# A change to a kernel

A Trainium2 kernel in raw Bass for eight cores. Each change is traced through the code before it is run; then its result is given, and at the end why.

## The reference

~~~python
import numpy as np
import jax
import jax.numpy as jnp
def _softmax(x, axis=-1):
    return jax.nn.softmax(x, axis=axis)
def _gelu(x):
    return jax.nn.gelu(x, approximate=True)
def _silu(x):
    return jax.nn.silu(x)
def _sigmoid(x):
    return jax.nn.sigmoid(x)
def _layernorm(x, axis=-1, eps=1e-5):
    m = jnp.mean(x, axis=axis, keepdims=True)
    v = jnp.var(x, axis=axis, keepdims=True)
    return (x - m) / jnp.sqrt(v + eps)
def _scatter_add(tgt, idx, src, axis=0):
    return tgt.at[idx].add(src)
def _segment_sum(src, seg, n):
    return jax.ops.segment_sum(src, seg, n)
kernel_name = 'mk_seq_preln_d1_jaxref_2048_46e308'
def setup_inputs(seed: int = 0):
    np.random.seed(seed)
    _w = jnp.asarray
    def _L0_attn_setup():
        import jax, jax.numpy as jnp
        import numpy as np
        from jax import lax
        B, N, D = (4, 4096, 2048)
        E = 128
        H = D // E
        CHUNK = 64
        EPS = 1e-06
        def rmsnorm(x, w):
            var = jnp.mean(jnp.square(x), axis=-1, keepdims=True)
            return x * lax.rsqrt(var + EPS) * w
        def chunked_gla(q, v, log_f):
            b, n, h, e = q.shape
            nc = n // CHUNK
            k = 1.0 - jnp.exp(log_f)
            def to_chunks(t):
                return t.reshape(b, nc, CHUNK, h, e).transpose(1, 0, 2, 3, 4)
            qs, ks_, vs, lfs = map(to_chunks, (q, k, v, log_f))
            A = jnp.cumsum(lfs, axis=2)
            mask = jnp.tril(jnp.ones((CHUNK, CHUNK), dtype=bool))
            def step(S, xs):
                qc, kc, vc, Ac = xs
                q_dec = qc * jnp.exp(Ac)
                k_dec = kc * jnp.exp(-Ac)
                scores = jnp.einsum('bthe,bshe->bhts', q_dec, k_dec)
                scores = jnp.where(mask[None, None], scores, 0.0)
                o_intra = jnp.einsum('bhts,bshe->bthe', scores, vc)
                o_inter = jnp.einsum('bthe,bhef->bthf', q_dec, S)
                A_last = Ac[:, -1]
                k_rem = kc * jnp.exp(A_last[:, None] - Ac)
                S_new = jnp.exp(A_last)[..., None] * S + jnp.einsum('bthe,bthf->bhef', k_rem, vc)
                return (S_new, o_intra + o_inter)
            S0 = jnp.zeros((b, h, e, e), dtype=q.dtype)
            _, o = lax.scan(step, S0, (qs, ks_, vs, A))
            return o.transpose(1, 0, 2, 3, 4).reshape(b, n, h, e)
        key = jax.random.key(seed)
        ks = jax.random.split(key, 6)
        std = 0.02
        x = jax.random.normal(ks[0], (B, N, D), dtype=jnp.float32)
        Wq = jax.random.normal(ks[1], (D, D), dtype=jnp.float32) * std
        Wk = jax.random.normal(ks[2], (D, D), dtype=jnp.float32) * std
        Wv = jax.random.normal(ks[3], (D, D), dtype=jnp.float32) * std
        Wo = jax.random.normal(ks[4], (D, D), dtype=jnp.float32) * std
        norm_w = jnp.ones((D,), dtype=jnp.float32)
        return {'x': x, 'Wq': Wq, 'Wk': Wk, 'Wv': Wv, 'Wo': Wo, 'norm_w': norm_w}
    _L0_attn_in = _L0_attn_setup()
    def _L0_ffn_setup():
        import jax, jax.numpy as jnp
        import numpy as np
        B, S, DIM = (2, 2048, 2048)
        INTER = 1024
        E = 8
        K = 2
        N_SHARED = 1
        ROUTE_SCALE = 1.0
        key = jax.random.key(seed)
        ks = jax.random.split(key, 8)
        s_in = 1.0 / np.sqrt(DIM)
        s_hid = 1.0 / np.sqrt(INTER)
        return {'x': jax.random.normal(ks[0], (B, S, DIM), dtype=jnp.float32), 'gate_w': jax.random.normal(ks[1], (E, DIM), dtype=jnp.float32) * s_in, 'w1': jax.random.normal(ks[2], (E, INTER, DIM), dtype=jnp.float32) * s_in, 'w2': jax.random.normal(ks[3], (E, DIM, INTER), dtype=jnp.float32) * s_hid, 'w3': jax.random.normal(ks[4], (E, INTER, DIM), dtype=jnp.float32) * s_in, 'ws1': jax.random.normal(ks[5], (N_SHARED * INTER, DIM), dtype=jnp.float32) * s_in, 'ws2': jax.random.normal(ks[6], (DIM, N_SHARED * INTER), dtype=jnp.float32) * s_hid, 'ws3': jax.random.normal(ks[7], (N_SHARED * INTER, DIM), dtype=jnp.float32) * s_in}
    _L0_ffn_in = _L0_ffn_setup()
    _d = {
        "L0_attn_x": _L0_attn_in["x"],
        "L0_attn_Wq": _L0_attn_in["Wq"],
        "L0_attn_Wk": _L0_attn_in["Wk"],
        "L0_attn_Wv": _L0_attn_in["Wv"],
        "L0_attn_Wo": _L0_attn_in["Wo"],
        "L0_attn_norm_w": _L0_attn_in["norm_w"],
        "L0_ffn_gate_w": _L0_ffn_in["gate_w"],
        "L0_ffn_w1": _L0_ffn_in["w1"],
        "L0_ffn_w2": _L0_ffn_in["w2"],
        "L0_ffn_w3": _L0_ffn_in["w3"],
        "L0_ffn_ws1": _L0_ffn_in["ws1"],
        "L0_ffn_ws2": _L0_ffn_in["ws2"],
        "L0_ffn_ws3": _L0_ffn_in["ws3"],
    }
    _x0 = _d["L0_attn_x"]
    _d["L0_attn_x"] = jax.random.normal(jax.random.fold_in(jax.random.key(seed), 1), (4, 4096, 2048), dtype=_x0.dtype)
    del _x0
    return _d
def reference(L0_attn_x, L0_attn_Wq, L0_attn_Wk, L0_attn_Wv, L0_attn_Wo, L0_attn_norm_w, L0_ffn_gate_w, L0_ffn_w1, L0_ffn_w2, L0_ffn_w3, L0_ffn_ws1, L0_ffn_ws2, L0_ffn_ws3):
    def _L0_attn_ref(x, Wq, Wk, Wv, Wo, norm_w):
        import jax, jax.numpy as jnp
        import numpy as np
        from jax import lax
        B, N, D = (4, 4096, 2048)
        E = 128
        H = D // E
        CHUNK = 64
        EPS = 1e-06
        def rmsnorm(x, w):
            var = jnp.mean(jnp.square(x), axis=-1, keepdims=True)
            return x * lax.rsqrt(var + EPS) * w
        def chunked_gla(q, v, log_f):
            b, n, h, e = q.shape
            nc = n // CHUNK
            k = 1.0 - jnp.exp(log_f)
            def to_chunks(t):
                return t.reshape(b, nc, CHUNK, h, e).transpose(1, 0, 2, 3, 4)
            qs, ks_, vs, lfs = map(to_chunks, (q, k, v, log_f))
            A = jnp.cumsum(lfs, axis=2)
            mask = jnp.tril(jnp.ones((CHUNK, CHUNK), dtype=bool))
            def step(S, xs):
                qc, kc, vc, Ac = xs
                q_dec = qc * jnp.exp(Ac)
                k_dec = kc * jnp.exp(-Ac)
                scores = jnp.einsum('bthe,bshe->bhts', q_dec, k_dec)
                scores = jnp.where(mask[None, None], scores, 0.0)
                o_intra = jnp.einsum('bhts,bshe->bthe', scores, vc)
                o_inter = jnp.einsum('bthe,bhef->bthf', q_dec, S)
                A_last = Ac[:, -1]
                k_rem = kc * jnp.exp(A_last[:, None] - Ac)
                S_new = jnp.exp(A_last)[..., None] * S + jnp.einsum('bthe,bthf->bhef', k_rem, vc)
                return (S_new, o_intra + o_inter)
            S0 = jnp.zeros((b, h, e, e), dtype=q.dtype)
            _, o = lax.scan(step, S0, (qs, ks_, vs, A))
            return o.transpose(1, 0, 2, 3, 4).reshape(b, n, h, e)
        b, n, d = x.shape
        q = jax.nn.silu(x @ Wq.T)
        f = jax.nn.sigmoid(x @ Wk.T)
        log_f = jax.nn.log_sigmoid(f)
        v = x @ Wv.T
        q, v, log_f = (t.reshape(b, n, H, E) for t in (q, v, log_f))
        o = chunked_gla(q, v, log_f)
        o = o.reshape(b, n, d)
        o = rmsnorm(o, norm_w)
        return o @ Wo.T
    def _L0_ffn_ref(x, gate_w, w1, w2, w3, ws1, ws2, ws3):
        import jax, jax.numpy as jnp
        import numpy as np
        B, S, DIM = (2, 2048, 2048)
        INTER = 1024
        E = 8
        K = 2
        N_SHARED = 1
        ROUTE_SCALE = 1.0
        shape = x.shape
        xf = x.reshape(-1, DIM)
        scores = jax.nn.softmax(xf @ gate_w.T, axis=-1)
        weights, idx = jax.lax.top_k(scores, K)
        weights = weights * ROUTE_SCALE
        h = jnp.einsum('td,eid->eti', xf, w1)
        g = jax.nn.silu(h) * jnp.einsum('td,eid->eti', xf, w3)
        eo = jnp.einsum('eti,edi->etd', g, w2)
        comb = jnp.einsum('tke,tk->te', jax.nn.one_hot(idx, E, dtype=xf.dtype), weights)
        y = jnp.einsum('etd,te->td', eo, comb)
        z = jax.nn.silu(xf @ ws1.T) * (xf @ ws3.T) @ ws2.T
        return (y + z).reshape(shape)
    x = L0_attn_x
    x = x + _L0_attn_ref(_layernorm(x, axis=-1), L0_attn_Wq, L0_attn_Wk, L0_attn_Wv, L0_attn_Wo, L0_attn_norm_w)
    x = x + _L0_ffn_ref(_layernorm(x, axis=-1), L0_ffn_gate_w, L0_ffn_w1, L0_ffn_w2, L0_ffn_w3, L0_ffn_ws1, L0_ffn_ws2, L0_ffn_ws3)
    return x
~~~

## The kernel

This version passes the check below. Parts that the changes do not touch are left out, as marked.

~~~python
import numpy as np
import concourse.bass as bass
import concourse.mybir as mybir
from concourse.bass_utils import run_bass_kernel_spmd
from concourse.alu_op_type import AluOpType as OP
F32 = mybir.dt.float32
BF16 = mybir.dt.bfloat16
I32 = mybir.dt.int32
U32 = mybir.dt.uint32
AF = mybir.ActivationFunctionType
AX = mybir.AxisListType
D = 2048
H = 16
TOK = 2048
PRE = 384
NG = 80
CAP = 640
NX = 8
SLOTS = NX * CAP
EPS_LN = 1e-5
EPS_RMS = 4e-6
FAR = 65536.0
SMALL = 2.0 ** -32
BACK = 2.0 ** 64
SB0 = 16512
BLOCKS = [(8, 8, [(0, 512), (512, 512)])]
BLOCKS += [(e, CAP // 128, [(0, 256), (256, CAP - 256)]) for e in range(NX)]
BLOCKS += [(8, 8, [(0, 512), (512, 512)])]
NB = len(BLOCKS)
WIDTHS = (256, 304, CAP - 256)
HN = {}
YN = {}
_h = _y = 0
for _b, (_e, _nt, _sp) in enumerate(BLOCKS):
    for _ic in range(8):
        for _s in range(len(_sp)):
            _h += 1
            HN[_b, _ic, _s] = _h
    for _t in range(_nt):
        for _d in range(4):
            _y += 1
            YN[_b, _t, _d] = _y
NRING = 18
NACC = 10
ABUF = [0, 1, 2, 3, 4, 0, 1, 2] + [3, 4, 0, 1, 2, 5] + [3, 4, 0, 1, 2, 5] + [6, 7, 8, 9]
AUSE = [ABUF[:_a].count(ABUF[_a]) for _a in range(24)]
MIXES = ((), (0,), (1, 2), (3,), (4, 5), (6,), (7, 8), (9,))
QH = [(g % 2, g // 2) for g in range(32)] + [(g // 16, g % 16) for g in range(32, NG)]
ON, PO, PH, TC = [], [], [], []
_at = {}
_on = _tc = 0
for _g, (_q, _h) in enumerate(QH):
    PO.append(_at.get("own"))
    PH.append(_at.get(_h))
    TC.append(_tc)
    _tc += 4 if _q else 3
    if _q:
        _on += 1
        _at["own"] = _g
    ON.append(_on)
    _at[_h] = _g
VU = [(0, 0), (1, 0)]
VAT = {}
for _g, (_q, _h) in enumerate(QH):
    _u = None
    if _q == 0 and _h % 2 == 1 and _h < 15:
        _u = (0, _h // 2 + 1)
    elif _q and _h % 2 == 0 and _h < 14:
        _u = (_q, _h // 2 + 1)
    elif 0 < _q < 4 and _h == 14:
        _u = (_q + 1, 0)
    if _u:
        VAT[_g] = _u
        VU.append(_u)
VN = {u: i for i, u in enumerate(VU)}
LEFT = (1, 2, 3, 4, 6)
LATE = ((1, 2), (3, 4), (6,))
def t_count(g, n):
    return TC[g] + n + 1
def own(g):
    return ON[g]
def w_index(g):
    return g // 2 if g < 32 else g - 16
def v_index(q, j):
    return j if q < 2 else (q - 1) * 8 + j
def wo_count(q, tt, dg):
    return (q - 1) * 16 + tt * 4 + dg + 1
def ln_index(q, i):
    return i if q == 0 else 3 + (q - 1) * 4 + i
class Kernel:
    def __init__(self):
        nc = self.nc = bass.Bass("TRN2", target_bir_lowering=False)
        din = lambda n, s: nc.dram_tensor(n, s, F32, kind="ExternalInput").ap()
# ... lines 94 to 104 left out
        self.out = nc.dram_tensor("out", [TOK, D], F32, kind="ExternalOutput").ap()
        dint = lambda n, s, dt: nc.dram_tensor(n, s, dt, kind="Internal").ap()
        self.y1d = dint("y1d", [TOK, D], F32)
        self.x2d = dint("x2d", [16, 128, D], BF16)
        self.xs = dint("xs", [SLOTS, D], BF16)
        self.eo = dint("eo", [SLOTS, D], BF16)
        at = lambda n, s, dt, o: nc.alloc_sbuf_tensor_at(n, s, dt, offset=SB0 + o)
        self.xT = [at("xT%d" % i, [128, 16, 512], BF16, i * 16384) for i in range(2)]
# ... lines 113 to 116 left out
        self.y1 = [at("y1_%d" % i, [128, D], F32, 98304 + i * 8192) for i in range(2)]
        self.x2T = at("x2T", [128, D], BF16, 114688)
        self.ob = at("ob", [128, 16, 512], BF16, 118784)
        o = 135168
# ... lines 121 to 173 left out
        self.g0 = [at("g0_%d" % i, [128, 8, 512], BF16, p) for i, p in enumerate((77824, 88064))]
        self.xg = [at("xg%d" % i, [128, 16, CAP], BF16, 20480 * i) for i in range(2)]
        self.xst = [at("xst%d" % i, [128, D], BF16, 40960 + 4096 * i) for i in range(5)]
        self.gb = at("gb", [128, 8, CAP], BF16, 77824)
        self.eos = [at("eos%d" % i, [128, D], BF16, 88064 + 4096 * i) for i in range(2)]
        self.sil = [at("sil%d" % i, [128, 512], BF16, 206464 + 1024 + 1024 * i) for i in range(2)]
# ... lines 180 to 200 left out
        self.ps = nc.alloc_psum_tensor("ps", [128, 8, 512], F32)
# ... lines 202 to 214 left out
        self.d_x2 = sem("d_x2")
        self.d_zero = sem("d_zero")
        self.d_sc = [sem("d_sc%d" % i) for i in range(3)]
        self.d_s0x = [sem("d_s0x%d" % i) for i in range(2)]
# ... lines 219 to 225 left out
        self.p_iota = sem("p_iota")
        self.v_cst = sem("v_cst")
        self.v_tmp = sem("v_tmp")
        self.v_ag1 = sem("v_ag1")
# ... lines 230 to 232 left out
        self.a_ln = sem("a_ln")
        self.t_k = sem("t_k")
        self.t_q = sem("t_q")
        self.t_v = sem("t_v")
# ... lines 237 to 302 left out
    def part(self, t, off, dims):
        b = t[:, :]
        return bass.AP(tensor=b.tensor, offset=b.offset + off, ap=[list(b.ap[0])] + dims)
    def halves(self, t, off, step, nt):
        return self.part(t, off, [[65, nt], [step, 2], [1, 64]])
    def groups(self, t, off, nt):
        return self.part(t, off, [[520, 2], [65, nt], [1, 64]])
    def tiles(self, t, nt):
        return self.part(t, 0, [[128, nt], [64, 2], [1, 64]])
    def pbf(self, b):
        return self.ps[:, b, :].bitcast(BF16)
    def take(self, t, key, freed):
        r = len(self.free)
        if r >= 3:
            t.wait_ge(self.free[r - 3][0], self.free[r - 3][1])
        self.free.append(freed)
        self.bank[key] = r % 3
        return r % 3
    def take8(self, t, key, freed):
        r = len(self.free8)
        if r >= 8:
            t.wait_ge(self.free8[r - 8][0], self.free8[r - 8][1])
        elif self.first8[r]:
            t.wait_ge(self.first8[r][0], self.first8[r][1])
        self.free8.append(freed)
        b = (3, 4, 5, 6, 7, self.late[0], self.late[1], self.late[2])[r % 8]
        self.bank[key] = b
        return b
    def pe_ln(self, t, q, i, src):
        L = ln_index(q, i)
        t.wait_ge(self.v_xn1, L + 1)
        for hf in range(2):
            b = self.take(t, ("ln", L, hf), (self.a_ln, 2 * L + hf + 1))
            for k in range(8):
                ins = t.transpose(self.pbf(b)[:, k * 128:(k + 1) * 128],
                                  src[:, (8 * hf + k) * 128:(8 * hf + k + 1) * 128], self.iden[:, :])
            ins.then_inc(self.t_ln, 1)
    def x_of(self, q):
        return self.xT[q % 2] if q else self.xpT
    def v_of(self, q, j):
        return self.v[j % 2] if q else self.vp[j % 2]
    def pe_k(self, t, g):
        q, i = QH[g][0], w_index(g)
        w = 384 if q == 0 else 512
        t.wait_ge(self.d_wk[i % 2], 16 * (i // 2 + 1))
        t.wait_ge(self.a_ln, 2 * (ln_index(q, 3 if q else 2) + 1))
        b = self.take(t, ("k", g), (self.a_th1, g + 1))
        for k in range(16):
            ins = t.matmul(self.ps[:, b, 0:w], self.wk[i % 2][:, k * 128:(k + 1) * 128],
                           self.x_of(q)[:, k, 0:w], start=(k == 0), stop=(k == 15))
        ins.then_inc(self.t_k, 1)
    def pe_q(self, t, g, half):
        q, i = QH[g][0], w_index(g)
        if half == 0:
            t.wait_ge(self.d_wq[i % 2], 16 * (i // 2 + 1))
            self.take(t, ("q", g), (self.v_qt, own(g)))
        b = self.bank["q", g]
        for k in range(8 * half, 8 * half + 8):
            ins = t.matmul(self.ps[:, b, :], self.wq[i % 2][:, k * 128:(k + 1) * 128],
                           self.xT[q % 2][:, k, :], start=(k == 0), stop=(k == 15))
        if half:
            ins.then_inc(self.t_q, 1)
# ... lines 365 to 377 left out
    def pe_wo(self, t, q, tt, dg, f0=0, f1=16):
        if f0 == 0:
            t.wait_ge(self.d_wo, 256)
            t.wait_ge(self.a_sq, 16 * (q - 1) + f1)
            self.take(t, ("wo", q, tt, dg), (self.v_y1, wo_count(q, tt, dg)))
        b = self.bank["wo", q, tt, dg]
        for f in range(f0, f1):
            ins = t.matmul(self.ps[:, b, :], self.ob[:, f, tt * 128:(tt + 1) * 128],
                           self.wo[:, f, dg * 512:(dg + 1) * 512], start=(f == 0), stop=(f == 15))
        if f1 == 16:
            ins.then_inc(self.t_wo, 1)
    def pe_x2(self, t, n, take):
        t.wait_ge(self.v_xn2, n + 1)
        for hf in range(2):
            b = take(t, ("x2", n, hf), (self.a_x2, 2 * n + hf + 1))
            for k in range(8):
                ins = t.transpose(self.pbf(b)[:, k * 128:(k + 1) * 128],
                                  self.xn2[n % 3][:, (8 * hf + k) * 128:(8 * hf + k + 1) * 128],
                                  self.iden[:, :])
            ins.then_inc(self.t_x2, 1)
    def pe_gate(self, t, n, take):
        t.wait_ge(self.a_x2, 2 * n + 2)
        b = take(t, ("gate", n), (self.v_lg, n + 1))
        for k in range(16):
            ins = t.matmul(self.ps[:, b, 0:8], self.x2T[:, k * 128:(k + 1) * 128],
                           self.gw[:, k * 8:(k + 1) * 8], start=(k == 0), stop=(k == 15))
        ins.then_inc(self.t_gate, 1)
    def pe_rank(self, t, n, take):
        t.wait_ge(self.v_sel, n + 1)
        b = take(t, ("rank", n), (self.v_cnt, n + 1))
        t.matmul(self.ps[:, b, 0:8], self.tri[:, :], self.sel[:, :], start=True, stop=True)
        t.matmul(self.ps[:, b, 8:16], self.ones[:, :], self.sel[:, :],
                 start=True, stop=True).then_inc(self.t_rank, 1)
# ... lines 411 to 423 left out
    def pe_left(self, t, q, step, take):
        n0 = 4 * (q - 1)
        if step == 1:
            self.pe_gate(t, n0 + 2, take)
        elif step == 2:
            self.pe_x2(t, n0 + 3, take)
        elif step == 3:
            self.pe_rank(t, n0 + 2, take)
            self.pe_gate(t, n0 + 3, take)
        elif step == 6:
            self.pe_rank(t, n0 + 3, take)
    def pe_ss(self, t, g):
        t.wait_ge(self.a_sq, own(g))
        q, h = QH[g]
        if h == 0 and q > 1:
            t.wait_ge(self.a_rc, q - 1)
        for i in range(4):
            ins = t.matmul(self.ps[:, 7, i:i + 1], self.sq[:, i * 128:(i + 1) * 128], self.ones[:, 0:1],
                           start=(h == 0 and i == 0), stop=(h == 15), skip_group_check=True)
        ins.then_inc(self.t_ss, 1)
    def pe_kt(self, t, g):
        t.wait_ge(self.v_kd, g + 1)
        if g:
            t.wait_ge(self.a_kT, g)
        for i in range(4 if QH[g][0] else 3):
            ins = t.transpose(self.pbf(4)[:, i * 128:(i + 1) * 128],
                              self.kd[:, i * 128:(i + 1) * 128], self.iden[:, :])
        ins.then_inc(self.t_kT, 1)
    def pe_sc(self, t, g):
        t.wait_ge(self.v_qt, own(g))
        if own(g) > 1:
            t.wait_ge(self.v_mask, own(g) - 1)
        for i in range(4):
            c = i * 128
            ins = t.matmul(self.ps[:, 3, c:c + 128], self.kd[:, c:c + 128],
                           self.qt[ON[g] % 2][:, c:c + 128], start=True, stop=True)
        ins.then_inc(self.t_sc, 1)
    def pe_u(self, t, g):
        q, h = QH[g]
        vt = self.v_of(q, h // 2)
        vc = (h % 2) * 128
        t.wait_ge(self.a_kT, g + 1)
        t.wait_ge(self.a_v, 2 * VN[q, h // 2] + 2)
        if g:
            t.wait_ge(self.v_T, TC[g])
        for i in range(4 if q else 3):
            ins = t.matmul(self.ps[:, 5, i * 128:(i + 1) * 128], self.kT[:, i * 128:(i + 1) * 128],
                           vt[:, i, vc:vc + 128], start=True, stop=True)
        ins.then_inc(self.t_u, 1)
# ... lines 473 to 487 left out
    def pe_program(self, t):
        t.wait_ge(self.v_cst, 1)
        for i in range(3):
            self.pe_ln(t, 0, i, self.xp[i])
# ... lines 492 to 558 left out
        r = t.value_load(self.flag[0:1, 0:1])
        with t.If(r > CAP):
            self.pe_general(t)
    def pe_xg(self, t, e):
        for j in range(5):
            n = 5 * e + j
            t.wait_ge(self.d_xst[j], 16 * (e + 1))
            for hf in range(2):
                b = self.take8(t, ("xg", n, hf), (self.v_xg if hf else self.a_xg, n + 1))
                for k in range(8):
                    ins = t.transpose(self.pbf(b)[:, k * 128:(k + 1) * 128],
                                      self.xst[j][:, (8 * hf + k) * 128:(8 * hf + k + 1) * 128],
                                      self.iden[:, :])
            ins.then_inc(self.t_xg, 1)
    def pe_ffn(self, t):
# ... lines 574 to 578 left out
        for b in range(NB):
# ... lines 580 to 582 left out
            if b == 0:
                t.wait_ge(self.v_flag, 1)
                count = [t.value_load(self.rows[0:1, e:e + 1]) for e in range(NX)]
            if b < NX:
                self.pe_xg(t, b)
            self.pe_down(t, b)
# ... lines 589 to 634 left out
    def pe_tail(self, t, b, c, wh, bk, w):
        for k in range(16):
            ins = t.matmul(self.ps[:, bk, 0:w], self.wr[c % NRING][:, k * 128:(k + 1) * 128],
                           self.xg[(b - 1) % 2][:, k, 256:256 + w], start=(k == 0), stop=(k == 15))
        ins.then_inc(self.t_u3 if wh else self.t_h, 1)
    def pe_down(self, t, b):
        nt, splits = BLOCKS[b][1], BLOCKS[b][2]
        t.wait_ge(self.v_g, HN[b, 7, len(splits) - 1])
        for ic in range(8):
            c = 24 * b + 16 + ic
            t.wait_ge(self.d_wr[c % NRING], 16 * (c // NRING + 1))
        for tt in range(4 if nt == 5 else nt):
            for dg in range(4):
                self.pe_y(t, b, tt, dg)
    def pe_y(self, t, b, tt, dg):
# ... lines 650 to 655 left out
        else:
            freed = (self.v_cmb, n - YN[NB - 2, CAP // 128 - 1, 3])
        bk = self.take8(t, ("y", b, tt, dg), freed)
        for ic in range(8):
# ... lines 660 to 667 left out
    def pe_fifth(self, t, b, some):
        for dg in range(4):
            if some:
                self.pe_y(t, b, 4, dg)
                continue
            m = (b - 1) * 10 + 8 + dg // 2 + 1
            bk = self.take8(t, ("y", b, 4, dg), (self.v_eo, m) if dg % 2 else (self.a_eo, m))
            c = 24 * b + 16
            t.matmul(self.ps[:, bk, 0:8], self.gb[:, 0, 0:128], self.wr[c % NRING][:, 0:8],
                     start=True, stop=True).then_inc(self.t_y, 1)
    def pe_general(self, t):
        ps = self.ps
        t.wait_ge(self.f_go, 1)
        n = 0
        for e in range(NX):
            for blk in range(4):
                u = 4 * e + blk
# ... lines 685 to 707 left out
    def act_rs1(self, a, L):
        a.wait_ge(self.v_ag1, L + 1)
        a.activation(self.mv1[:, 2:3], self.mv1[:, 1:2], AF.Ln, bias=EPS_LN).then_inc(self.a_tmp, 1)
        self.na_tmp += 1
        a.wait_ge(self.a_tmp, self.na_tmp)
        a.activation(self.mv1[:, 3:4], self.mv1[:, 2:3], AF.Exp, scale=-0.5).then_inc(self.a_rs1, 1)
    def act_rs0(self, a, L):
        a.wait_ge(self.v_ag1, L + 1)
        a.activation(self.mvp[:, L, 2:3], self.mvp[:, L, 1:2], AF.Ln, bias=EPS_LN).then_inc(self.a_tmp, 1)
        self.na_tmp += 1
        a.wait_ge(self.a_tmp, self.na_tmp)
        a.activation(self.mvp[:, L, 3:4], self.mvp[:, L, 2:3], AF.Exp, scale=-0.5).then_inc(self.a_rs1, 1)
    def act_ln(self, a, q, i):
        L = ln_index(q, i)
        for hf in range(2):
            a.wait_ge(self.t_ln, 2 * L + hf + 1)
            b = self.bank["ln", L, hf]
            a.copy(self.x_of(q)[:, 8 * hf:8 * hf + 8, i * 128:(i + 1) * 128],
                   self.pbf(b).rearrange("p (k t) -> p k t", t=128)).then_inc(self.a_ln, 1)
    def act_v(self, a, q, j, p):
        n = VN[q, j]
        nt = 4 if q else 3
        if p == 0 and q == 0 and j >= 2:
            a.wait_ge(self.t_u, 2 * (2 * j - 3) + 1)
        elif p == 0 and q and v_index(q, j) >= 2:
            a.wait_ge(self.t_o, 2 * v_index(q, j) - 2)
        a.wait_ge(self.t_v, 2 * n + p + 1)
        m = min(2, nt - 2 * p)
        a.copy(self.v_of(q, j)[:, 2 * p:2 * p + m, :],
               self.ps[:, self.bank["v", n, p], 0:256 * m].rearrange("p (i e) -> p i e", e=256)
               ).then_inc(self.a_v, 1)
    def act_gates(self, a, g):
        nt = 4 if QH[g][0] else 3
        a.wait_ge(self.a_th1, g + 1)
        if g:
            a.wait_ge(self.v_scan, g)
        src = self.tiles(self.th, nt)
        a.activation(self.halves(self.AB, 1, 520, nt), src, AF.Tanh, scale=0.25, bias=0.25)
        a.activation(self.halves(self.AB, 261, 520, nt), src, AF.Exp, scale=-0.5,
                     bias=-0.5).then_inc(self.a_w, 1)
    def act_th1(self, a, g):
        w = 512 if QH[g][0] else 384
        a.wait_ge(self.t_k, g + 1)
        if g and own(g - 1):
            a.wait_ge(self.v_qq, own(g - 1))
        if g:
            a.wait_ge(self.a_w, g)
        a.activation(self.th[:, 0:w], self.ps[:, self.bank["k", g], 0:w], AF.Tanh,
                     scale=0.5).then_inc(self.a_th1, 1)
    def act_ob(self, a, g):
        q, h = QH[g]
        a.wait_ge(self.t_o, own(g))
        if own(g) > 1:
            a.wait_ge(self.t_ss, own(g) - 1)
        if q > 1 and h == 0:
            a.wait_ge(self.t_wo, wo_count(q - 1, 3, 3))
        a.mul(self.ob[:, h, :], self.ps[:, 6, :], self.nw[:, h:h + 1])
        a.activation(self.sq[:, :], self.ps[:, 6, :], AF.Square).then_inc(self.a_sq, 1)
    def act_rcol(self, a, q):
        a.wait_ge(self.t_ss, 16 * q)
        if q > 1:
            a.wait_ge(self.v_y1, wo_count(q - 1, 3, 3))
        a.activation(self.rcol[:, 4:8], self.ps[:, 7, 0:4], AF.Ln, scale=1.0 / D,
                     bias=EPS_RMS).then_inc(self.a_tmp, 1)
        self.na_tmp += 1
        a.wait_ge(self.a_tmp, self.na_tmp)
        a.activation(self.rcol[:, 0:4], self.rcol[:, 4:8], AF.Exp, scale=-0.5).then_inc(self.a_rc, 1)
    def act_rs2(self, a, n):
        a.wait_ge(self.v_ag2, n + 1)
        a.activation(self.mv2[:, 2:3], self.mv2[:, 1:2], AF.Ln, bias=EPS_LN).then_inc(self.a_tmp, 1)
        self.na_tmp += 1
        a.wait_ge(self.a_tmp, self.na_tmp)
        a.activation(self.mv2[:, 3:4], self.mv2[:, 2:3], AF.Exp, scale=-0.5).then_inc(self.a_rs2, 1)
    def act_x2(self, a, n):
        if n == 0:
            a.wait_ge(self.d_zero, 16 * (SLOTS // 128))
        else:
            a.wait_ge(self.d_x2, 16 * n)
            a.wait_ge(self.t_gate, n)
        for hf in range(2):
            a.wait_ge(self.t_x2, 2 * n + hf + 1)
            a.copy(self.x2T[:, 1024 * hf:1024 * (hf + 1)],
                   self.pbf(self.bank["x2", n, hf])).then_inc(self.a_x2, 1)
    def act_ex(self, a, n):
        a.wait_ge(self.v_mx, n + 1)
        if n:
            a.wait_ge(self.v_idx, n)
        a.activation(self.ex[:, :], self.mx[:, :], AF.Exp, bias=self.rt[:, 0:1],
                     accum_out=self.rt[:, 1:2]).then_inc(self.a_ex, 1)
    def act_kt(self, a, g):
        w = 512 if QH[g][0] else 384
        a.wait_ge(self.t_kT, g + 1)
        if g:
            a.wait_ge(self.t_u, g)
        a.copy(self.kT[:, 0:w], self.pbf(4)[:, 0:w]).then_inc(self.a_kT, 1)
    def act_sp(self, a, g):
        h = QH[g][1]
        a.wait_ge(self.v_Gs, g + 1)
        a.wait_ge(self.v_T, t_count(PH[g], 3 if QH[PH[g]][0] else 2))
        if own(g) > 1:
            a.wait_ge(self.t_o, own(g) - 1)
        for i in range(4):
            if i:
                a.wait_ge(self.v_T, t_count(g, i - 1))
            src = self.Tt[:, i - 1, :] if i else self.T[:, h, :]
            a.mul(self.Sp[:, i * 128:(i + 1) * 128], src, self.Gs[:, g % 2, i:i + 1]).then_inc(self.a_sp, 1)
    def act_thq(self, a, g):
        a.wait_ge(self.t_q, own(g))
        a.wait_ge(self.a_w, g + 1)
        a.activation(self.th[:, :], self.ps[:, self.bank["q", g], :], AF.Tanh,
                     scale=0.5).then_inc(self.a_thq, 1)
    def act_wo_block(self, a, q):
        n0 = 4 * (q - 1)
        self.act_rcol(a, q)
        for tt in range(4):
            if tt >= 1:
                self.act_rs2(a, n0 + tt - 1)
            if tt >= 2:
                self.act_ex(a, n0 + tt - 2)
            if tt >= 1:
                self.act_x2(a, n0 + tt - 1)
        self.act_rs2(a, n0 + 3)
    def act_program(self, a):
        self.na_tmp = 0
        a.wait_ge(self.v_cst, 1)
        self.act_rs0(a, 0)
        self.act_rs0(a, 1)
        self.act_ln(a, 0, 0)
        self.act_rs0(a, 2)
        self.act_ln(a, 0, 1)
        self.act_ln(a, 0, 2)
        self.act_rs0(a, 3)
        self.act_rs0(a, 4)
        for p in range(2):
            self.act_v(a, 0, 0, p)
        self.act_rs0(a, 5)
# ... lines 844 to 847 left out
        self.act_th1(a, 0)
        a.wait_ge(self.v_cst, 2)
        self.act_gates(a, 0)
        for p in range(2):
# ... lines 852 to 907 left out
        r = a.value_load(self.flag[0:1, 0:1])
        with a.If(r > CAP):
            a.wait_ge(self.f_go, 1)
            for n in range(8 * 4 * NX):
                a.wait_ge(self.f_h, n + 1)
                if n:
                    a.wait_ge(self.f_gd, n)
                a.activation(self.fs[:, :], self.ps[:, 0, :], AF.Silu).then_inc(self.f_sil, 1)
    def act_ffn(self, a):
        for b, (e, nt, splits) in enumerate(BLOCKS):
            for ic in range(8):
# ... lines 919 to 927 left out
                if b == 0 and ic < 2:
                    self.act_ex(a, 14 + ic)
            if b < NX:
                for j in range(5):
                    n = 5 * b + j
# ... lines 933 to 945 left out
    def dve_stats(self, v, L, src):
        for j in range(4):
            ins = v.bn_stats(self.st1[:, 6 * j:6 * j + 6], src[:, 512 * j:512 * (j + 1)])
        ins.then_inc(self.v_tmp, 1)
        self.nv_tmp += 1
        v.wait_ge(self.v_tmp, self.nv_tmp)
        v.bn_aggr(self.mv1[:, 0:2], self.st1[:, :]).then_inc(self.v_ag1, 1)
    def dve_stats1(self, v, L):
        v.wait_ge(self.d_xb, 16 * (L - 6))
        v.wait_ge(self.v_xn1, L)
        self.dve_stats(v, L, self.xb)
    def dve_norm(self, v, L, src):
        v.wait_ge(self.a_rs1, L + 1)
        v.wait_ge(self.v_ag1, L + 1)
        v.tensor_scalar(src[:, :], src[:, :], self.mv1[:, 0:1], self.mv1[:, 3:4],
                        OP.subtract, OP.mult).then_inc(self.v_xn1, 1)
    def dve_gates(self, v, g):
        nt = 4 if QH[g][0] else 3
        v.wait_ge(self.a_w, g + 1)
        f = self.groups(self.AB, 1, nt)
        w = self.groups(self.AB, 261, nt)
        v.tensor_scalar(f, f, 0.5, 0.5, OP.mult, OP.add)
        v.tensor_single_scalar(w, w, 1.0, OP.add).then_inc(self.v_f2, 1)
# ... lines 969 to 999 left out
    def dve_mask(self, v, g):
        v.wait_ge(self.t_sc, own(g))
        if own(g) > 1:
            v.wait_ge(self.t_o, own(g) - 1)
        mb = self.mask[:, :]
        mk = bass.AP(tensor=mb.tensor, offset=mb.offset, ap=[list(mb.ap[0]), [0, 4], [1, 128]])
        v.tensor_tensor(self.scb[:, :].rearrange("p (i t) -> p i t", t=128),
                        self.ps[:, 3, :].rearrange("p (i t) -> p i t", t=128), mk,
                        OP.mult).then_inc(self.v_mask, 1)
# ... lines 1009 to 1026 left out
    def dve_q(self, v, g):
        b = self.bank["q", g]
        v.wait_ge(self.a_thq, own(g))
        v.scalar_tensor_tensor(self.ps[:, b, :], self.th[:, :], 1.0, self.ps[:, b, :],
                               OP.add, OP.mult).then_inc(self.v_qq, 1)
        v.wait_ge(self.v_qq, own(g))
        v.wait_ge(self.v_scan, g + 1)
        if own(g) > 2:
            v.wait_ge(self.t_o, own(g) - 2)
        v.tensor_tensor(self.tiles(self.qt[ON[g] % 2], 4), self.ps[:, b, :].rearrange(
            "p (i s t) -> p i s t", s=2, t=64), self.halves(self.FW, 260, 261, 4),
            OP.mult).then_inc(self.v_qt, 1)
    def dve_norm2(self, v, n):
        v.wait_ge(self.a_rs2, n + 1)
        if n >= 3:
            v.wait_ge(self.d_sc[n % 3], 32 * (n // 3))
            v.wait_ge(self.t_x2, 2 * (n - 2))
        v.tensor_scalar(self.xn2[n % 3][:, :], self.y1[n % 2][:, :], self.mv2[:, 0:1], self.mv2[:, 3:4],
                        OP.subtract, OP.mult).then_inc(self.v_xn2, 1)
    def dve_lg(self, v, n):
        v.wait_ge(self.t_gate, n + 1)
        if n:
            v.wait_ge(self.v_sel, n)
        v.tensor_copy(self.lg[:, :], self.ps[:, self.bank["gate", n], 0:8]).then_inc(self.v_lg, 1)
# ... lines 1051 to 1071 left out
    def dve_rank(self, v, n):
        b = self.bank["rank", n]
        v.wait_ge(self.t_rank, n + 1)
        if n:
            v.wait_ge(self.v_cnt, n)
        v.tensor_tensor(self.r8[:, :], self.ps[:, b, 0:8], self.cnt[:, :], OP.add).then_inc(self.v_tmp, 1)
        self.nv_tmp += 1
        v.wait_ge(self.v_tmp, self.nv_tmp)
        v.tensor_tensor(self.cnt[:, :], self.ps[:, b, 8:16], self.cnt[:, :], OP.add).then_inc(self.v_cnt, 1)
    def dve_place(self, v, n):
# ... lines 1082 to 1091 left out
        v.wait_ge(self.v_tmp, self.nv_tmp)
        v.tensor_scalar(rt[:, 6:8], rt[:, 4:6], float(CAP), None, OP.is_ge)
        v.tensor_scalar(rt[:, 10:12], self.ex[:, 0:2], rt[:, 8:9], None, OP.mult)
        v.scalar_tensor_tensor(rt[:, 12:14], rt[:, 2:4], float(CAP), rt[:, 4:6], OP.mult,
                               OP.add).then_inc(self.v_tmp, 1)
        self.nv_tmp += 1
# ... lines 1098 to 1115 left out
    def dve_left(self, v, q, step):
        n0 = 4 * (q - 1)
        if step in (1, 4):
            self.dve_pick(v, n0 + 2 + step // 4)
        elif step in (3, 6):
            self.dve_place(v, n0 + 1 + step // 3)
# ... lines 1122 to 1148 left out
    def dve_consts(self, v):
# ... lines 1150 to 1159 left out
        v.tensor_scalar(self.mask[64:128, 64:128], self.xrow[64:128, 64:128], 0.0, BACK,
                        OP.is_le, OP.mult).then_inc(self.v_cst, 1)
    def dve_clear(self, v):
        v.memset(self.ones[:, :], 1.0)
        v.memset(self.rst[:, :], 0.0)
        v.memset(self.AB[:, :], 0.0).then_inc(self.v_tmp, 1)
        self.nv_tmp += 1
        v.wait_ge(self.v_tmp, self.nv_tmp)
        v.memset(self.part(self.rst, 0, [[65, 16]]), SMALL)
        v.memset(self.ql[:, 0, :], 0.0)
        v.memset(self.cnt[:, :], 0.0)
        v.memset(self.T[:, :, :], 0.0).then_inc(self.v_cst, 1)
    def dve_stats0(self, v, L):
        v.wait_ge(self.d_xp[L], 16)
        if L:
            v.wait_ge(self.v_ag1, L)
        for j in range(4):
            ins = v.bn_stats(self.st1[:, 6 * j:6 * j + 6], self.xp[L][:, 512 * j:512 * (j + 1)])
        ins.then_inc(self.v_tmp, 1)
        self.nv_tmp += 1
        v.wait_ge(self.v_tmp, self.nv_tmp)
        v.bn_aggr(self.mvp[:, L, 0:2], self.st1[:, :]).then_inc(self.v_ag1, 1)
    def dve_norm0(self, v, L):
        v.wait_ge(self.a_rs1, L + 1)
        v.tensor_scalar(self.xp[L][:, :], self.xp[L][:, :], self.mvp[:, L, 0:1], self.mvp[:, L, 3:4],
                        OP.subtract, OP.mult).then_inc(self.v_xn1, 1)
    def dve_program(self, v):
# ... lines 1187 to 1202 left out
        self.dve_norm0(v, 6)
        v.wait_ge(self.v_cst, 2)
        self.dve_gates(v, 0)
        self.dve_chain(v, 0)
        self.dve_G(v, 0)
        v.memset(self.x2T[:, :], 0.0).then_inc(self.v_cst, 1)
        for g in range(31):
            q, h = QH[g]
# ... lines 1211 to 1253 left out
        r = v.value_load(self.flag[0:1, 0:1])
        with v.If(r > CAP):
            self.dve_general(v)
    def dve_mix(self, v, T):
        b, u = ABUF[8 + T], AUSE[8 + T]
        y = self.acc[b]
        g1, g2 = self.gg[T % 3]
        v.wait_ge(self.d_acc[b], 16 * (u + 1))
        v.wait_ge(self.d_gg[T % 3], 32 * (T // 3 + 1))
        v.scalar_tensor_tensor(y[:, :], g1[:, :], self.wts[:, T, 0:1], y[:, :], OP.mult,
                               OP.add).then_inc(self.v_tmp, 1)
        self.nv_tmp += 1
        v.wait_ge(self.v_tmp, self.nv_tmp)
        v.scalar_tensor_tensor(y[:, :], g2[:, :], self.wts[:, T, 1:2], y[:, :], OP.mult,
                               OP.add).then_inc(self.v_mix, 1)
    def dve_ffn(self, v):
        for b, (e, nt, splits) in enumerate(BLOCKS):
            for ic in range(8):
# ... lines 1272 to 1286 left out
                if b == NB - 1:
                    for T in MIXES[ic]:
                        self.dve_mix(v, T)
            if b < NX:
                for j in range(5):
                    n = 5 * b + j
# ... lines 1293 to 1314 left out
            else:
                for tt in range(nt):
                    T = 8 + tt
                    y = self.acc[ABUF[T + 8]]
                    if T < 14:
                        self.dve_mix(v, T + 2)
                    v.wait_ge(self.v_mix, T + 1)
                    for dg in range(4):
                        sl = slice(dg * 512, (dg + 1) * 512)
                        v.wait_ge(self.t_y, YN[b, tt, dg])
                        v.tensor_tensor(y[:, sl], self.ps[:, self.bank["y", b, tt, dg], :], y[:, sl],
                                        OP.add).then_inc(self.v_cmb, 1)
    def dve_general(self, v):
        v.wait_ge(self.f_go, 1)
        n = 0
        for e in range(NX):
            for blk in range(4):
                u = 4 * e + blk
                for ic in range(8):
                    v.wait_ge(self.f_sil, 8 * u + ic + 1)
                    if n:
                        v.wait_ge(self.f_y, n)
                    v.tensor_tensor(self.fg[:, ic, :], self.fs[:, :], self.ps[:, 1, :],
                                    OP.mult).then_inc(self.f_gd, 1)
                for tt in range(4):
                    v.wait_ge(self.f_y, n + 1)
                    v.wait_ge(self.f_ld, 16 * (n + 1))
                    for dg in range(4):
                        sl = slice(dg * 512, (dg + 1) * 512)
                        ins = v.scalar_tensor_tensor(self.fo[:, sl], self.ps[:, 4 + dg, :],
                                                     self.cov[:, 4 * blk + tt, e:e + 1], self.fo[:, sl],
                                                     OP.mult, OP.add)
                    ins.then_inc(self.f_add, 1)
                    n += 1
    def pool_wk(self, p, i):
        if i >= 2:
            p.wait_ge(self.t_k, 2 * (i - 2) + 2 if i - 2 < 16 else i - 2 + 17)
        p.dma_start(self.wk[i % 2][:, :], self.wk_t[i % 16, :, :]).then_inc(self.d_wk[i % 2], 16)
    def pool_wq(self, p, i):
        if i >= 2:
            p.wait_ge(self.t_q, i - 1)
        p.dma_start(self.wq[i % 2][:, :], self.wq_t[i % 16, :, :]).then_inc(self.d_wq[i % 2], 16)
    def pool_wv(self, p, i, n):
        if i:
            p.wait_ge(self.t_v, 2 * (n + 1))
        for hf in range(2):
            p.dma_start(self.wv[:, 2048 * hf:2048 * (hf + 1)],
                        self.wv_t[i % 8, :, 2048 * hf:2048 * (hf + 1)]).then_inc(self.d_wv[hf], 16)
    def pool_wv_next(self, p, u):
        if u[0] != 1 and v_index(u[0], u[1]) < 31:
            self.pool_wv(p, v_index(u[0], u[1]) + 1, VN[u])
    def pool_xb(self, p, q, i):
        L = ln_index(q, i)
        if L > 7:
            p.wait_ge(self.t_ln, 2 * L)
        r = ((q - 1) * 4 + i) * 128
        p.dma_start(self.xb[:, :], self.x_own[r:r + 128, :]).then_inc(self.d_xb, 16)
    def pool_scatter(self, p, n):
        p.wait_ge(self.v_idx, n + 1)
        p.wait_ge(self.v_xn2, n + 1)
        if n == 0:
            p.wait_ge(self.d_zero, 16 * (SLOTS // 128))
        for c in range(2):
            p.indirect_dma_start(self.xs[:, :],
                                 bass.IndirectOffsetOnAxis(self.idx[:, n, c:c + 1].bitcast(U32), 0),
                                 self.xn2[n % 3][:, :], None, bounds_check=self.limit,
                                 oob_is_err=False).then_inc(self.d_sc[n % 3], 16)
    def pool_gather(self, p, T):
        if T < 3:
            for i in range(2):
                p.wait_ge(self.d_eo[i], 16 * 20)
            p.wait_ge(self.d_x2, 16 * 16)
            p.wait_ge(self.t_gate, 16)
        else:
            p.wait_ge(self.v_mix, T - 2)
        for c in range(2):
            p.indirect_dma_start(self.gg[T % 3][c][:, :], None, self.eo[:, :],
                                 bass.IndirectOffsetOnAxis(self.idx[:, T, c:c + 1].bitcast(U32), 0),
                                 bounds_check=self.limit, oob_is_err=False).then_inc(self.d_gg[T % 3], 16)
    def pool_chunk(self, p, c):
        b, j = c // 24, c % 24
        e = BLOCKS[b][0]
        if c < NRING:
            if c == 0:
                p.wait_ge(self.t_k, NG - 1)
            elif c == 1:
                p.wait_ge(self.t_k, NG)
            elif c == 2:
                p.wait_ge(self.t_v, 80)
            elif c == 4:
                p.wait_ge(self.t_q, 63)
            elif c == 5:
                p.wait_ge(self.t_q, 64)
            elif c == 6:
                p.wait_ge(self.t_ss, 64)
                p.wait_ge(self.v_T, t_count(NG - 1, 3))
            elif c == 14:
                p.wait_ge(self.t_wo, 64)
        else:
            o, i = (c - NRING) // 24, (c - NRING) % 24
            if i < 16:
                p.wait_ge(self.t_u3, HN[o, i // 2, len(BLOCKS[o][2]) - 1])
            else:
                p.wait_ge(self.t_y, YN[o, BLOCKS[o][1] - 1, 3])
        src = self.w2_t[e, j - 16, :, :] if j >= 16 else (self.w3_t if j % 2 else self.w1_t)[e, j // 2, :, :]
        p.dma_start(self.wr[c % NRING][:, :], src).then_inc(self.d_wr[c % NRING], 16)
    def pool_program(self, p):
        self.limit = p.to_reg(SLOTS - 1)
        p.iota(self.xrow[:, :], [[-1, 128]], channel_multiplier=1,
               allow_small_or_imprecise_dtypes=True).then_inc(self.p_iota, 1)
        p.iota(self.iota8[:, :], [[1, 8]], channel_multiplier=0,
               allow_small_or_imprecise_dtypes=True).then_inc(self.p_iota, 1)
        for i in range(3):
            p.dma_start(self.xp[i][:, :], self.x_pre[i * 128:(i + 1) * 128, :]).then_inc(self.d_xp[i], 16)
        self.pool_wv(p, 0, 0)
        for i in range(4):
            p.dma_start(self.xp[3 + i][:, :], self.x_own[i * 128:(i + 1) * 128, :]).then_inc(self.d_xp[3 + i], 16)
        self.pool_wk(p, 0)
        self.pool_wq(p, 0)
        self.pool_wk(p, 1)
        p.dma_start(self.nw[:, :], self.nw_t[:, :]).then_inc(self.d_cst, 16)
# ... lines 1436 to 1480 left out
        r = p.value_load(self.flag[0:1, 0:1])
        with p.If(r > CAP):
            p.wait_ge(self.f_go, 1)
            n = 0
            for e in range(NX):
                for blk in range(4):
                    u = 4 * e + blk
# ... lines 1488 to 1497 left out
    def sp_x(self, s, n):
        if n >= 2:
            s.wait_ge(self.d_y1[n % 2], 16 * (n // 2))
            s.wait_ge(self.v_xn2, n - 1)
        s.dma_start(self.y1[n % 2][:, :], self.x_own[n * 128:(n + 1) * 128, :]).then_inc(self.d_xr[n % 2], 16)
    def sp_y1(self, s, n):
        s.wait_ge(self.v_y1, 4 * (n + 1))
        s.dma_start(self.y1d[n * 128:(n + 1) * 128, :], self.y1[n % 2][:, :]).then_inc(self.d_y1[n % 2], 16)
    def sp_x2(self, s, n):
        s.wait_ge(self.a_x2, 2 * (n + 1))
        s.dma_start(self.x2d[n, :, :], self.x2T[:, :]).then_inc(self.d_x2, 16)
    def sp_acc(self, s, a):
        T = a if a < 8 else a - 8
        b, u = ABUF[a], AUSE[a]
        if u:
            s.wait_ge(self.d_out[b], 16 * u)
        elif b < 2:
            s.wait_ge(self.d_y1[b], 16 * 8)
            s.wait_ge(self.v_xn2, 15 + b)
        elif b == 2:
            for i in range(3):
                s.wait_ge(self.d_sc[i], 32 * len(range(i, 16, 3)))
        elif b < 5:
            s.wait_ge(self.t_wo, 64)
        elif b == 5:
            for i in range(2):
                s.wait_ge(self.d_eo[i], 16 * 20)
        else:
            s.wait_ge(self.t_u3, HN[NB - 1, 7, 1])
        if 8 <= a < 16:
            s.wait_ge(self.d_out[ABUF[a - 8]], 16 * (AUSE[a - 8] + 1))
        s.dma_start(self.acc[b][:, :], self.y1d[T * 128:(T + 1) * 128, :]).then_inc(self.d_acc[b], 16)
    def sp_out(self, s, a):
        T = a if a < 8 else a - 8
        b = ABUF[a]
        if a < 8:
            s.wait_ge(self.v_z, 4 * (a + 1))
            dst = self.y1d
        else:
            if T < 8:
                s.wait_ge(self.v_mix, T + 1)
            else:
                s.wait_ge(self.v_cmb, 4 * (T - 7))
            dst = self.out
        s.dma_start(dst[T * 128:(T + 1) * 128, :], self.acc[b][:, :]).then_inc(self.d_out[b], 16)
    def sp_last(self, s):
        for dg in range(4):
            sl = slice(dg * 512, (dg + 1) * 512)
            s.wait_ge(self.v_cmb, 29 + dg)
            s.dma_start(self.out[15 * 128:16 * 128, sl], self.acc[ABUF[23]][:, sl]).then_inc(
                self.d_out[ABUF[23]], 16)
    def sp_xst(self, s, e, j):
        if e == 0 and j == 0:
            for i in range(3):
                s.wait_ge(self.d_sc[i], 32 * len(range(i, 16, 3)))
            s.wait_ge(self.t_wo, 64)
        if e:
            s.wait_ge(self.t_xg, 5 * (e - 1) + j + 1)
        r = e * CAP + j * 128
        s.dma_start(self.xst[j][:, :], self.xs[r:r + 128, :]).then_inc(self.d_xst[j], 16)
    def sp_program(self, s):
        s.wait_ge(self.v_cst, 3)
        for i in range(SLOTS // 128):
            if i % 5 == 0:
                s.wait_ge(self.t_k, 3 * (i // 5) + 4)
            s.dma_start(self.xs[i * 128:(i + 1) * 128, :], self.x2T[:, :]).then_inc(self.d_zero, 16)
        s.wait_ge(self.t_u, 31)
        self.sp_x(s, 0)
        self.sp_x(s, 1)
        for q in range(1, 5):
            n0 = 4 * (q - 1)
            self.sp_y1(s, n0)
            self.sp_x(s, n0 + 2)
            self.sp_y1(s, n0 + 1)
            self.sp_x2(s, n0)
            self.sp_x(s, n0 + 3)
            self.sp_y1(s, n0 + 2)
            self.sp_x2(s, n0 + 1)
            if q == 4:
                s.wait_ge(self.t_q, 64)
                s.wait_ge(self.t_v, 80)
                for i in range(4):
                    s.dma_start(self.s0x[1][:, i, :], self.x2d[4 + i, :, :]).then_inc(self.d_s0x[1], 16)
            self.sp_y1(s, n0 + 3)
            self.sp_x2(s, n0 + 2)
            if q < 4:
                self.sp_x(s, n0 + 4)
                self.sp_x2(s, n0 + 3)
                self.sp_x(s, n0 + 5)
            if q == 3:
                s.wait_ge(self.t_q, 48)
                s.wait_ge(self.t_v, 2 * VN[3, 7] + 2)
                s.wait_ge(self.d_x2, 16 * 8)
                for i in range(4):
                    s.dma_start(self.s0x[0][:, i, :], self.x2d[i, :, :]).then_inc(self.d_s0x[0], 16)
        self.sp_x2(s, 15)
        self.sp_acc(s, 0)
        self.sp_acc(s, 1)
        for j in range(5):
            self.sp_xst(s, 0, j)
        for a in range(2, 5):
            self.sp_acc(s, a)
        for a in range(8):
            self.sp_out(s, a)
            if a + 5 < 8:
                self.sp_acc(s, a + 5)
            if a < 5:
                self.sp_xst(s, 1, a)
        for e in range(NX):
            if 1 <= e < NX - 1:
                for j in range(5):
                    self.sp_xst(s, e + 1, j)
            for tt in range(5):
                m = 5 * e + tt
                s.wait_ge(self.a_eo, 2 * (m + 1))
                s.wait_ge(self.v_eo, 2 * (m + 1))
                r = e * CAP + tt * 128
                s.dma_start(self.eo[r:r + 128, :], self.eos[m % 2][:, :]).then_inc(self.d_eo[m % 2], 16)
                if e == 6 and tt < 4:
                    s.wait_ge(self.t_u3, HN[7, 7, 1])
                    s.wait_ge(self.d_x2, 16 * 16)
                    s.dma_start(self.s3x[0][:, tt, :], self.x2d[8 + tt, :, :]).then_inc(self.d_s3x[0], 16)
                if e == 2:
                    self.sp_acc(s, 8 + tt)
            if e == 6:
# ... lines 1623 to 1639 left out
        with s.If(r > CAP):
# ... lines 1641 to 1643 left out
            for e in range(NX):
                for blk in range(4):
# ... lines 1646 to 1650 left out
                    for tt in range(4):
                        T = 4 * blk + tt
# ... lines 1653 to 1659 left out
    def build(self):
        self.xrow = self.ramp
        with self.nc.Block() as blk:
            blk.tensor(self.pe_program)
            blk.scalar(self.act_program)
            blk.vector(self.dve_program)
            blk.gpsimd(self.pool_program)
            blk.sync(self.sp_program)
        return self.nc
ORDER = np.concatenate([np.arange(63, -1, -1), np.arange(64, 128)])
def _rows(x):
    return np.ascontiguousarray(x.reshape(-1, 128, D)[:, ORDER, :].reshape(-1, D))
# ... lines 1672 to 1674 left out
    def qk_tile(W):
        return np.ascontiguousarray(
            W.reshape(H, 128, 16, 128).transpose(0, 3, 2, 1).reshape(H, 128, D))
# ... lines 1678 to 1692 left out
def make_in_maps(inp):
    x = np.asarray(inp["L0_attn_x"])
    w = _tile_weights(inp)
    maps = []
    for core in range(8):
        b, half = core // 2, core % 2
        m = dict(w)
        m["x_own"] = _rows(x[b, half * TOK:(half + 1) * TOK, :])
        pre = x[b, TOK - PRE:TOK, :] if half else np.zeros((PRE, D), np.float32)
        m["x_pre"] = _rows(pre)
        maps.append(m)
    return maps
def kernel(**inp):
    maps = make_in_maps(inp)
    nc = Kernel().build()
    res = run_bass_kernel_spmd(nc, maps, core_ids=list(range(8)))
    out = np.empty((4, 4096, D), np.float32)
    for core in range(8):
        b, half = core // 2, core % 2
        o = res.results[core]["out"].reshape(16, 128, D)
        t = np.empty_like(o)
        t[:, ORDER, :] = o
        out[b, half * TOK:(half + 1) * TOK, :] = t.reshape(TOK, D)
    return out
~~~

## The check

Each version is built for the chip and then run in the instruction-level simulator with its race detector on. The run must end, and the outputs must be finite and agree with the reference within bounds. A version can fail by a data race, a semaphore race, a deadlock, NaN or inf, wrong values, a read of memory that it has not written, or a refusal by the build. The simulator fills memory that was never written with NaN and refuses most reads of bytes that still belong to an earlier tile. The race detector takes semaphore waits and drains, with what follows from them, as order. Queue order serves between TensorE's matmuls and transposes, except in the row-tile case below; on another engine it does not order a compute instruction's write after an earlier compute instruction's read, whatever the distance. It also counts as data races, when nothing orders them, two engines on one PSUM bank and 32-partition quadrant, reads included; two matmuls from different row tiles of one tiling mode into one bank and quadrant; and two Pool instructions in which different Q7 cores both read or both write the same 16 partitions, the cores being counted from each operand's start partition. A wait on an engine's compute instruction covers its earlier compute instructions. Most reads of SBUF or PSUM bytes last written under another tensor's name are refused, padding included.

## Change 1, to the kernel above

~~~diff
--- before.py
+++ after.py
@@ -779,9 +779,7 @@
         a.wait_ge(self.a_tmp, self.na_tmp)
         a.activation(self.mv2[:, 3:4], self.mv2[:, 2:3], AF.Exp, scale=-0.5).then_inc(self.a_rs2, 1)
     def act_x2(self, a, n):
-        if n == 0:
-            a.wait_ge(self.d_zero, 16 * (SLOTS // 128))
-        else:
+        if n:
             a.wait_ge(self.d_x2, 16 * n)
             a.wait_ge(self.t_gate, n)
         for hf in range(2):
@@ -1372,8 +1370,6 @@
     def pool_scatter(self, p, n):
         p.wait_ge(self.v_idx, n + 1)
         p.wait_ge(self.v_xn2, n + 1)
-        if n == 0:
-            p.wait_ge(self.d_zero, 16 * (SLOTS // 128))
         for c in range(2):
             p.indirect_dma_start(self.xs[:, :],
                                  bass.IndirectOffsetOnAxis(self.idx[:, n, c:c + 1].bitcast(U32), 0),
@@ -1556,11 +1552,6 @@
         r = e * CAP + j * 128
         s.dma_start(self.xst[j][:, :], self.xs[r:r + 128, :]).then_inc(self.d_xst[j], 16)
     def sp_program(self, s):
-        s.wait_ge(self.v_cst, 3)
-        for i in range(SLOTS // 128):
-            if i % 5 == 0:
-                s.wait_ge(self.t_k, 3 * (i // 5) + 4)
-            s.dma_start(self.xs[i * 128:(i + 1) * 128, :], self.x2T[:, :]).then_inc(self.d_zero, 16)
         s.wait_ge(self.t_u, 31)
         self.sp_x(s, 0)
         self.sp_x(s, 1)
~~~

### Trace

1. The diff, in order.
   - `act_x2`: for n = 0 the wait on `d_zero` at 16 * 40 = 640 goes. For n > 0 the waits on `d_x2` and `t_gate` stay. The buffer guarded is `x2T`.
   - `pool_scatter`: for n = 0 the wait on `d_zero` at 640 goes. The buffer guarded is the DRAM tensor `xs`.
   - `sp_program`: the wait `v_cst` 3 goes, with eight waits on `t_k` (4, 7, ... 25) and 40 DMAs that copy `x2T` [128, 2048] into rows `i * 128` of `xs`.

2. `act_x2`, n = 0. Does the ACT copy into `x2T` still come after `v.memset(self.x2T[:, :], 0.0)` on the Vector engine? The copy waits for `t_x2` 1. `pe_x2` reaches that after `v_xn2` 1, which comes from `dve_norm2`, whose `y1` depends on `wo` output. The memset stands before the `for g in range(31)` loop in `dve_program`, so it precedes `dve_norm2` on that queue, and a wait on an engine's compute instruction covers its earlier compute ones. The old readers of `x2T`, the 40 DMAs, are gone, so their write-after-read hazard goes too. Closed.

3. The waits lost on the SP queue. `sp_x(0)` loads `y1[0]` at offset 98304 with no wait of its own, since n < 2. The line before it, `s.wait_ge(self.t_u, 31)`, stays. `t_u` 31 means `pe_u` for g = 30 is done. It waited for `a_kT` 31, hence `v_kd` 31, and the `t_k` count needed for those gates exceeds the last removed wait, 25. `v_cst` 3 is an increment of the memset, and the Vector instructions of the loop that follow it cover it. No order needed by `y1` is lost. Closed.

4. Semaphore counts. `d_zero` now has no printed increment. Does a printed wait on it remain? Both printed waits, in `act_x2` and `pool_scatter`, are removed along with the producer. Parts of `sp_program` and `pool_program` are left out, and the verdict does not rest on them. On the printed lines nothing hangs.

5. `pool_scatter`, first, middle and last trip. For n = 0 it waits for `v_idx` 1 and `v_xn2` 1, then sends two indirect DMAs to `xs`, each with 128 rows. No zeroing write is left to collide with. For n = 7 and n = 15 the waits are 8 and 16. Within one pass the destination slots come from `rank` plus expert times `CAP`, as `rt[:, 12:14]` shows, with out-of-bounds indices dropped by `bounds_check=self.limit`. No race appears between zeroing and scatter.

6. How much of `xs` does the scatter write? It has SLOTS = 8 * 640 = 5120 rows. There are 16 tiles, two choices each: 16 * 2 * 128 = 4096 row writes at most. At least 5120 - 4096 = 1024 rows receive nothing. The `xs` tensor is `kind="Internal"`, so no input fills it. The removed DMAs were its only other printed writer.

7. Are the unwritten rows read? `sp_xst` takes `r = e * CAP + j * 128` and loads `self.xs[r:r + 128, :]`.
   - First trip e = 0, j = 0: rows 0 to 127.
   - Middle trip e = 3, j = 4: rows 2432 to 2559.
   - Last e = 7, j = 4: rows 4992 to 5119.

   The printed calls cover e = 0, e = 1, and then e + 1 for e from 1 to 6, each with all five j, so all 5120 rows are loaded with no test on the expert's count. With an expert near the mean of 512 rows, the j = 4 load is mostly rows never written. The totals make at least 1024 such rows certain on every schedule and for every routing.

8. Could skipped blocks spare them? The counts in `rows` are loaded in `pe_ffn` and gate `pe_fifth` and the tail widths, but `pe_xg` runs for every b < NX and transposes all of `xst[j]`, j = 0 to 4, unconditionally. The load itself has already happened by then. The unwritten rows hold the simulator's NaN fill, which the transposes would carry into `xg`. A column per token might keep that NaN out of gathered rows, but the read of unwritten memory stands before that.

9. Weighing. Ordering around `x2T`, `y1` and the scatter holds. The fault that is certain is the read by `sp_xst` of DRAM rows of `xs` that no one wrote. It is met first at the expert loads, before any NaN could reach an output. The forecast is a failure as a read of never-written memory, with NaN on the way as the next most likely name for the same event.

Verdict before the run: it reads memory that it has not written, or goes out of bounds (chance of passing: 4 in 100).

### Result

The version produced NaN or inf.

~~~text
NonfiniteError: xs has 202752 nan elements, 77.34375%
~~~

## Why change 1 failed

Another version passed the same check. Against the failing version:

~~~diff
--- before.py
+++ after.py
@@ -20,6 +20,7 @@
 EPS_LN = 1e-5
 EPS_RMS = 4e-6
 FAR = 65536.0
+SURE = 384
 SMALL = 2.0 ** -32
 BACK = 2.0 ** 64
 SB0 = 16512
@@ -779,7 +780,9 @@
         a.wait_ge(self.a_tmp, self.na_tmp)
         a.activation(self.mv2[:, 3:4], self.mv2[:, 2:3], AF.Exp, scale=-0.5).then_inc(self.a_rs2, 1)
     def act_x2(self, a, n):
-        if n:
+        if n == 0:
+            a.wait_ge(self.d_zero, 16 * (NX * (CAP - SURE) // 128))
+        else:
             a.wait_ge(self.d_x2, 16 * n)
             a.wait_ge(self.t_gate, n)
         for hf in range(2):
@@ -1370,6 +1373,8 @@
     def pool_scatter(self, p, n):
         p.wait_ge(self.v_idx, n + 1)
         p.wait_ge(self.v_xn2, n + 1)
+        if n == 0:
+            p.wait_ge(self.d_zero, 16 * (NX * (CAP - SURE) // 128))
         for c in range(2):
             p.indirect_dma_start(self.xs[:, :],
                                  bass.IndirectOffsetOnAxis(self.idx[:, n, c:c + 1].bitcast(U32), 0),
@@ -1552,6 +1557,11 @@
         r = e * CAP + j * 128
         s.dma_start(self.xst[j][:, :], self.xs[r:r + 128, :]).then_inc(self.d_xst[j], 16)
     def sp_program(self, s):
+        s.wait_ge(self.v_cst, 3)
+        for e in range(NX):
+            s.wait_ge(self.t_k, 3 * e + 4)
+            for r in range(e * CAP + SURE, (e + 1) * CAP, 128):
+                s.dma_start(self.xs[r:r + 128, :], self.x2T[:, :]).then_inc(self.d_zero, 16)
         s.wait_ge(self.t_u, 31)
         self.sp_x(s, 0)
         self.sp_x(s, 1)
~~~

The rule comes from the check: memory never written is filled with NaN. `xs` is `kind="Internal"`, and the change removed the 40 DMAs that copied a zeroed `x2T` over its 40 * 128 = 5120 rows. The scatter writes at most 16 * 2 * 128 = 4096 rows, so at least 1024 keep the fill. `sp_xst` loads whole blocks of 128 rows whatever an expert's count is. The message fits one such load: 202752 / 0.7734375 = 262144 = 128 * 2048 elements, and 202752 / 2048 = 99 unwritten rows, leaving 29 written. The message does not name the load; likely it is a `sp_xst` block where an expert's rows end.

The repair's loop in `sp_program` zeroes, per expert, the two blocks from `e * CAP + SURE`. That is 16 DMAs, which the restored waits at 256 order before the first scatter and before the `x2T` copy. It cures the fault only where each expert receives at least `SURE = 384` rows on each core; the pass supports that for the tested inputs alone. Fewer rows would bring the same read back (not run).

On a chip those rows would hold whatever HBM held. The Trainium skill's TensorE page gives a transpose as `in.T @ identity`, with slots on the contracted side, but does not say whether a stale NaN would spread, so harm is unsettled.

The trace in hindsight. The cause was right; the named form of failure differed. Steps 6 and 7 decided it: 5120 - 4096 = 1024 rows without a writer, and loads over all rows. Step 9 named the right event, but it and the verdict ranked the names wrongly by putting the unwritten read first and NaN second: the message reports NaN in `xs`, not a refused read. The other printed counts stand, including waits 4 to 25 and the 640. Step 8's claim that counts "gate `pe_fifth` and the tail widths" rests on left-out lines of `pe_ffn`; its "might keep that NaN out" is a guess that the run stopped too early to test. Step 2's `wo` dependence and step 3's cover by loop instructions also lean on left-out lines. The result settles that unwritten rows are loaded, and nothing about the chip.

To carry over. When a change drops the initial fill of a scatter target, compare the most rows the scatter can write with the rows later loaded in whole blocks, and name a writer for each remaining row. A partial fill needs a lower bound on each expert's count.
